# A change to a kernel

A Trainium2 kernel in raw Bass. Each change is traced through the code before it is run; then its result is given, and at the end why.

## The inputs

The reference program's inputs, by name, type and shape:

~~~text
L0_attn_hidden_states: float32 [8, 256, 256]
L0_attn_wq: float32 [256, 2048]
L0_attn_wk: float32 [256, 512]
L0_attn_wv: float32 [256, 512]
L0_attn_wo: float32 [2048, 256]
L0_attn_query_scale: float32 [128]
L0_attn_key_scale: float32 [128]
L0_ffn_Wg: float32 [8, 256, 256]
L0_ffn_Wu: float32 [8, 256, 256]
L0_ffn_Wd: float32 [8, 256, 256]
L0_ffn_Ga: float32 [2, 256, 64]
L0_ffn_Gb: float32 [2, 64, 256]
L0_ffn_Ua: float32 [2, 256, 64]
L0_ffn_Ub: float32 [2, 64, 256]
L0_ffn_Da: float32 [2, 256, 64]
L0_ffn_Db: float32 [2, 64, 256]
L0_ffn_Wr: float32 [256, 8]
L0_ffn_temperature: float32 [1]
L0_c: float32 [8, 256]
L0_wmod: float32 [256, 1536]
~~~

## The kernel

This version passes the check below. Parts that the changes do not touch are left out, as marked.

~~~python
from contextlib import ExitStack
import numpy as np
import concourse.bass as bass
from concourse import mybir
F32 = mybir.dt.float32
F32R = mybir.dt.float32r
ALU = mybir.AluOpType
ACT = mybir.ActivationFunctionType
AX_X = mybir.AxisListType.X
P = 128
B, S, E = 8, 256, 256
H, KV, D = 16, 4, 128
G = H // KV
WIN, CAP, EPS = 128, 50.0, 1e-6
LN_EPS = 1e-5
NE, F, R, NL = 8, 256, 64, 2
TT = S // P
KT = E // P
NT = B * TT
SLOTS = H // 2
QKV = (2 * KV + H) * D
CHUNK = 512
CHUNKS = QKV // CHUNK
CENTER = 1.0 / np.e
LOWER, UPPER = 0.5 - float(np.log(4.0 / 3.0)), 0.5
SCALE = 1.0 / float(np.sqrt(D)) / CAP
ORDER = (NL, NL + 1, *range(NL), *range(NL + 2, NE))
LOW = {e: n for e, n in enumerate(ORDER) if n < NL}
WK, WQ, WV = 0, (1, 2, 4, 5), 3
PROJ = [("k", 0, 0), ("k", 0, 1), ("q", 0, 0), ("q", 0, 1), ("v", 0, 0), ("q", 1, 0),
        ("q", 1, 1), ("v", 0, 1), ("q", 2, 0), ("q", 2, 1), ("q", 3, 0), ("q", 3, 1)]
NP = len(PROJ)
ROT = [u for u in PROJ if u[0] != "v"]
NR = len(ROT)
NQ = NR - TT
RING = 4
SLOT_PROJ = [[(0, 8)], [(0, 9), (0, 10)], [(0, 11)], [(1, 0), (1, 1)], [(1, 2)], [(1, 3), (1, 4)], [(1, 5)], [(1, 6), (1, 7)]]
SLOT_TURN = [[(0, 5)], [(0, 6)], [(0, 7)], [(0, 8), (0, 9)], [(1, 0)], [(1, 1), (1, 2)], [(1, 3)], [(1, 4)]]
ALL = B * SLOTS
FIRST, LAST = -3, ALL + 1
FIRST_PROJ = {-3: (0, 1), -2: (2, 3), -1: (4, 5), 0: (6, 7), 1: (8, 9), 2: (10, 11)}
FIRST_TURN = {-2: (0, 1), -1: (2, 3), 0: (4,), 1: (5,), 2: (6, 7), 3: (8, 9)}
LOADS = [("w", 0), ("w", 1), ("w", 3), ("w", 2), ("w", 4), ("w", 5), ("o", 0), ("o", 1), ("o", 2), ("o", 3)]
SLOT_SPLIT = {-3: [2], -2: [3], -1: [4], 0: [5], 1: [6], 3: [7], 5: [8], 7: [9]}
RAW_RING = 3
LATE = NT // 4 - 1
TILES = [(e, n) for e in range(2) for n in range(LATE)] + [(0, LATE), (1, LATE)] + [(e, n) for e in range(2, NE) for n in range(NT // 4)]
FIRST_OF = {e: min(m for m, tile in enumerate(TILES) if tile[0] == e) for e in range(NE)}
LAST_OF = {e: max(m for m, tile in enumerate(TILES) if tile[0] == e) for e in range(NE)}
SLOT_UP = {59: [0], 60: [1], 61: [2], 62: [3], 63: [4], 64: [5, 6], 65: [7]}
SLOT_DOWN = {61: [0], 62: [1], 63: [2], 64: [3], 65: [4, 5]}
NEXT = 4
SMOOTH = 14
SLOT_H2 = {56: [0], 57: [1], 59: [2, 4], 60: [3, 5], 63: [6]}
SLOT_EXPERT = {57: [(0, 0)], 58: [(0, 1)], 60: [(0, 2)], 62: [(1, 0), (1, 1)], 63: [(1, 2)]}
SLOT_ROUTE = {59: [0], 60: [1, 2]}
LATE_ROUTE = {NEXT + 1: [0], NEXT + 2: [1, 2]}
LOW_STEPS = {NEXT + 1: [0], NEXT + 2: [1, 2], NEXT + 4: [3], NEXT + 5: [4, 5]}
EXPERT_STEPS = {FIRST_OF[e] - 1 if e == 2 else FIRST_OF[e] - 2: [e] for e in range(2, NE)}
TOKENS = (slice(0, 4 * LATE), slice(4 * LATE, NT))
STEPS = 28
BATCH_OF_H2 = [b for s in sorted(SLOT_H2) for b in SLOT_H2[s]] + [B - 1]
SHARED = 60
def rot_of(p):
    return ROT.index(PROJ[p])
def live(s):
    return 0 <= s < ALL
def units_of(s):
    b, i = divmod(s, SLOTS)
    first = [(0, p) for p in FIRST_PROJ.get(s, ())]
    return first + [(b + later, p) for later, p in SLOT_PROJ[i] if 0 < b + later < B]
def turns_of(s):
    b, i = divmod(s, SLOTS)
    first = [(0, r) for r in FIRST_TURN.get(s, ())]
    return first + [(b + later, r) for later, r in SLOT_TURN[i] if 0 < b + later < B]
def turns_h(s):
    b, i = divmod(s, SLOTS)
    return i == 2 and 0 <= b < B - 1
def second(s, place):
    b, i = divmod(s, SLOTS)
    return b - 1 if i == place and 1 <= b < B else None
def turn_list():
    order = [(("h", 0), 0)]
    for s in range(FIRST, LAST + 1):
        here = [("o", s - 2)] if live(s - 2) else []
        here += [("h", s // SLOTS + 1)] if turns_h(s) else []
        here += [("r", b, r) for b, r in turns_of(s)]
        here += [("h2", second(s, 5))] if second(s, 5) is not None else []
        here += [("l", second(s, 6))] if second(s, 6) is not None else []
        for key in here:
            order.append((key, 0 if s > SHARED else (order[-1][1] + 1) % 2))
    return order + [(("h2", B - 1), 0), (("l", B - 1), 0)]
TURN_LIST = turn_list()
TURN = {key: n for n, (key, bank) in enumerate(TURN_LIST)}
def bank_of(key):
    return TURN_LIST[TURN[key]][1]
def before(n, bank):
    found = [key for key, used in TURN_LIST[:n] if used == bank]
    return found[-1] if found else None
def up_pair(g):
    return 0 if g < 2 * LATE else (g + 1) % 2
def down_bank(d):
    return 0 if d < 4 else d % 2
def last_with(kind, n):
    return max((g for g in range(n) if kind(g) == kind(n)), default=None)
def down_before(d):
    m, half = divmod(d, 2)
    return max((2 * w + half for w in range(m) if TILES[w][1] == TILES[m][1]), default=None)
def build(nc, a, out):
    ctx = ExitStack()
    at = [-(-nc.sbuf_base // 32) * 32]
    def place(name, shape, dt, offset):
        return nc.alloc_sbuf_tensor_at(name, shape, dt, offset=offset)
    def sb(name, shape, dt=F32):
        offset = at[0]
        at[0] += -(-4 * int(np.prod(shape[1:])) // 32) * 32
        return place(name, shape, dt, offset)
    def ps(name, shape):
        return ctx.enter_context(nc.psum_tensor(name, shape, F32))
    def sem(name):
        return ctx.enter_context(nc.semaphore(name))
    with ctx:
# ... lines 123 to 141 left out
        ssq = sb("ssq", [P, 2, 4])
# ... lines 143 to 181 left out
        sq = sb("sq", [P, 2, 4, D])
# ... lines 183 to 191 left out
        BLOCK, HALF = 4 * KT * CHUNK, 4 * 6 * F
# ... lines 193 to 207 left out
        EARLY = 4 * LATE
# ... lines 209 to 215 left out
        def raw_w(c):
            kind, n = LOADS[c]
            return raw_p[:, n] if kind == "w" else raw_o[:, n % RAW_RING]
        wmod_sb = x_all[:, TT:TT + 6 * KT, :].rearrange("p (k j) e -> p k (j e)", k=KT)
        grow, gabs, gsgn, gfin = (spare[0:B, n, :] for n in range(4))
        gates_dram = nc.dram_tensor("gate_rows_dram", (B, 2 * E), F32, kind="Internal").ap()
# ... lines 222 to 261 left out
        square_ready = sem("square_ready")
        summed = sem("summed")
        rotated = sem("rotated")
        root_ready = sem("root_ready")
# ... lines 266 to 340 left out
            def gate(b):
                sp.dma_start(gates_a[:, b % 2, :], gates_dram[b, 0:E].unsqueeze(0).broadcast_to([P, E])).then_inc(gates_in[b % 2], 16)
            def expert(e):
                sp.dma_start(raw_e[:, e % 2], a["we"][:, e]).then_inc(expert_in[e % 2], 16)
# ... lines 345 to 367 left out
        def _(pe):
            def three(dst, hi, lo, w_h, w_l, first, last):
                pe.matmul(dst, hi, w_h, start=first, stop=False, skip_group_check=True)
                pe.matmul(dst, hi, w_l, start=False, stop=False, skip_group_check=True)
                return pe.matmul(dst, lo, w_h, start=False, stop=last, skip_group_check=True)
# ... lines 373 to 398 left out
            def turn_h(b):
                bank = bank_of(("h", b))
                if b == 0:
                    pe.wait_ge(ident_in, 16)
                bank_free(TURN[("h", b)], bank)
                pe.wait_ge(ln_done, 2 * b + 2)
                for k in range(KT):
                    for t in range(TT):
                        mm = pe.transpose(ps_turn[:, bank, k * S + t * P:k * S + (t + 1) * P], xn[:, t, k * P:(k + 1) * P], ident[:])
                mm.then_inc(h_turned, 1)
            def turn_rows(b, r):
                bank = bank_of(("r", b, r))
                bank_free(TURN[("r", b, r)], bank)
                pe.wait_ge(rows_ready, NR * b + r + 1)
                for i in range(4):
                    mm = pe.transpose(ps_turn[:, bank, i * P:(i + 1) * P], rows[:, (NR * b + r) % RING, i, :], ident[:])
                mm.then_inc(rope_turned, 1)
            def turn_o(s):
                bank = bank_of(("o", s))
                bank_free(TURN[("o", s)], bank)
                pe.wait_ge(o_rows_ready, TT * s + TT)
                for t in range(TT):
                    for h in range(2):
                        mm = pe.transpose(ps_turn[:, bank, (2 * t + h) * P:(2 * t + h + 1) * P], o_rows[:, t, h, :], ident[:])
                mm.then_inc(o_turned, 1)
            def project(b, p):
                kind, g, t = PROJ[p]
                u = NP * b + p
                if u >= 2:
                    b2, p2 = divmod(u - 2, NP)
                    if PROJ[p2][0] == "v":
                        pe.wait_ge(v_ready, TT * b2 + PROJ[p2][2] + 1)
                    else:
                        pe.wait_ge(rotated, NR * b2 + rot_of(p2) + 1)
                pe.wait_ge(h_split, b + 1)
                c = WK if kind == "k" else WV if kind == "v" else WQ[g]
                if b == 0:
                    pe.wait_ge(w_lo_done, LOADS.index(("w", c)) + 1)
                for k in range(KT):
                    mm = three(ps_proj[:, u % 2, :], h_hi[:, k, t * P:(t + 1) * P], h_lo[:, k, t * P:(t + 1) * P],
                               w_hi[:, c, k, :], w_lo[:, c, k, :], k == 0, k == KT - 1)
                mm.then_inc(proj_ready, 1)
            def scores(s):
                b, i = divmod(s, SLOTS)
                g, pair = divmod(i, 2)
                pe.wait_ge(q_split, NQ * b + 2 + 2 * g)
                pe.wait_ge(k_split, TT * b + TT)
                if s:
                    pe.wait_ge(exp_done, s)
                for t in range(TT):
                    q = slice(2 * pair, 2 * pair + 2)
                    mm = three(ps_s[:, t, :], kT_hi[b % 2][:, t, g, :], kT_lo[b % 2][:, t, g, :],
                               qT_hi[g % 2][:, q, :].rearrange("p h s -> p (h s)"),
                               qT_lo[g % 2][:, q, :].rearrange("p h s -> p (h s)"), True, True)
                mm.then_inc(scores_ready, 1)
            def weighted(s, t):
                b, i = divmod(s, SLOTS)
                pe.wait_ge(masked, 2 * s + 2)
                if s or t:
                    pe.wait_ge(o_rows_ready, TT * s + t)
                if i == 0:
                    pe.wait_ge(v_ready, TT * b + TT)
                if s == 0 and t == 0:
                    pe.wait_ge(mod_ready, 4)
                for h in range(2):
                    for k in range(TT):
                        at = (2 * k + h) * S + t * P
                        mm = pe.matmul(ps_o[:, h * (D + 1):(h + 1) * (D + 1)], probs[:, s % 2, at:at + P],
                                       vaug[b % 2][:, k, i // 2, :], start=(h == 0 and k == 0), stop=(k == TT - 1),
                                       skip_group_check=True)
                mm.then_inc(pv_ready, 1)
            def out_proj(s):
                b, pair = divmod(s, SLOTS)
                pe.wait_ge(o_split, s + 1)
                if pair == 0:
                    pe.wait_ge(y_gated, b) if b else pe.wait_ge(gate_rows, 1)
                if b == 0:
                    pe.wait_ge(w_lo_done, LOADS.index(("o", pair // 2)) + 1)
                for t in range(TT):
                    for h in range(2):
                        mm = three(ps_y[:, t * E:(t + 1) * E], oT_hi[:, t, h, :], oT_lo[:, t, h, :],
                                   wo_hi[:, 2 * pair + h, :], wo_lo[:, 2 * pair + h, :],
                                   pair == 0 and t == 0 and h == 0, pair == SLOTS - 1 and h == 1)
                if pair == SLOTS - 1:
                    mm.then_inc(y_ready, 1)
            def turn_h2(b):
                bank = bank_of(("h2", b))
                bank_free(TURN[("h2", b)], bank)
                pe.wait_ge(ln2_done, TT * b + TT)
                for k in range(KT):
                    for t in range(TT):
                        mm = pe.transpose(ps_turn[:, bank, k * S + t * P:k * S + (t + 1) * P], xn[:, t, k * P:(k + 1) * P], ident[:])
                mm.then_inc(h2_turned, 1)
            def router_logits(b):
                bank = bank_of(("l", b))
                bank_free(TURN[("l", b)], bank)
                pe.wait_ge(h2_mod, 2 * b + 2)
                pe.wait_ge(small_in, 48)
                for t in range(TT):
                    for k in range(KT):
                        mm = pe.matmul(ps_turn[:, bank, t * NE:(t + 1) * NE], h2f[b][:, k, t * P:(t + 1) * P], wr[:, k, :],
                                       start=(t == 0 and k == 0), stop=(k == KT - 1), skip_group_check=True)
                mm.then_inc(logits_ready, 1)
            def up(g):
                m, f = divmod(g, 2)
                e, n = TILES[m]
                if m == FIRST_OF[e]:
                    pe.wait_ge(we_split, 3 * e + 2)
                if e == 0:
                    pe.wait_ge(h2_split, 1 + max(BATCH_OF_H2.index(b) for b in (2 * n, 2 * n + 1)))
                pair = up_pair(g)
                if (was := last_with(up_pair, g)) is not None:
                    pe.wait_ge(mid_done, was + 1)
                elif pair == 0:
                    pe.wait_ge(rotated, NR * B)
                else:
                    pe.wait_ge(exp_done, ALL)
                for dst, w0 in ((ps_g[pair], 0), (ps_u[pair], 2)):
                    for k in range(KT):
                        mm = three(dst, we_hi[e % 2][:, w0 + k, f * P:(f + 1) * P], we_lo[e % 2][:, w0 + k, f * P:(f + 1) * P],
                                   h2_hi[n][:, k, :], h2_lo[n][:, k, :], k == 0, k == KT - 1)
                    mm.then_inc(gu_ready, 1)
            def down(d):
                m, half = divmod(d, 2)
                e, n = TILES[m]
                bank = down_bank(d)
                pe.wait_ge(we_split, 3 * e + 3)
                pe.wait_ge(mid_split, 2 * m + 2)
                if (was := last_with(down_bank, d)) is not None:
                    pe.wait_ge(acc_done, 2 * was + 2)
                elif bank == 0:
                    bank_free(len(TURN_LIST), 1)
                else:
                    pe.wait_ge(o_rows_ready, TT * ALL)
                for t in range(2):
                    at_t = slice((2 * half + t) * P, (2 * half + t + 1) * P)
                    for f in range(2):
                        mm = three(ps_d[bank][:, t * E:(t + 1) * E], mid_hi[:, m % 2, f, at_t], mid_lo[:, m % 2, f, at_t],
                                   we_hi[e % 2][:, 4 + f, :], we_lo[e % 2][:, 4 + f, :], t == 0 and f == 0, f == 1)
                mm.then_inc(down_ready, 1)
# ... lines 539 to 546 left out
                    pe.wait_ge(we_added, i - 1)
                for k in range(KT):
                    mm = pe.matmul((ps_y[:], ps_turn[:, 0, :])[i % 2][:, k * F:(k + 1) * F], lowA[:, e, m3, k * P:(k + 1) * P],
                                   lowB[:, e, m3, :], start=(k == 0), stop=True, skip_group_check=True)
                mm.then_inc(low_ready, 1)
            def slot(s):
                units, turns = units_of(s), turns_of(s)
                if live(s):
                    scores(s)
                if live(s - 2):
                    turn_o(s - 2)
                if turns_h(s):
                    turn_h(s // SLOTS + 1)
                if live(s - 1):
                    weighted(s - 1, 0)
                for bb, p in units[:1]:
                    project(bb, p)
                for g in SLOT_UP.get(s, ())[:1]:
                    up(g)
                if live(s - 1):
                    weighted(s - 1, 1)
                for bb, r in turns[:1]:
                    turn_rows(bb, r)
                for bb, p in units[1:]:
                    project(bb, p)
                for bb, r in turns[1:]:
                    turn_rows(bb, r)
                if (b2 := second(s, 5)) is not None:
                    turn_h2(b2)
                if (b2 := second(s, 6)) is not None:
                    router_logits(b2)
                for d in SLOT_DOWN.get(s, ()):
                    down(d)
                if live(s - 2):
                    out_proj(s - 2)
                for g in SLOT_UP.get(s, ())[1:]:
                    up(g)
            def keep_busy(count):
                for _ in range(count):
                    pe.matmul(ps_s[:, 1, 0:P], probs[:, 0, 0:P], probs[:, 0, 0:P], start=True, stop=True, skip_group_check=True)
            pe.wait_ge(zeroed, 1)
            keep_busy(8)
            pe.wait_ge(silu_c, 1)
            pe.wait_ge(wmod_in[0], 16)
            modulation_columns(ps_s[:, 0, :], (0, 1))
# ... lines 592 to 622 left out
        def _(act):
# ... lines 624 to 636 left out
            def modulate(b):
                bank = bank_of(("h", b))
                act.wait_ge(h_turned, b + 1)
                if b:
                    act.wait_ge(h_split, b)
                for k in range(KT):
                    act.activation(hf[:, k, :], ps_turn[:, bank, k * S:(k + 1) * S], ACT.Identity,
                                   bias=modc[:, b, k:k + 1], scale=modc[:, b, 2 + k:3 + k]).then_inc(h_mod, 1)
            def h_head(b):
                act.wait_ge(h_mod, 2 * b + 2)
                if b:
                    act.wait_ge(proj_ready, NP * b)
                act.activation(h_hi[:], hf[:], ACT.Copy).then_inc(h_hi_done, 1)
            def square(b, p):
                u = NP * b + p
                act.wait_ge(proj_ready, u + 1)
                if PROJ[p][0] == "v":
                    t = PROJ[p][2]
                    if b >= 2:
                        act.wait_ge(pv_ready, TT * SLOTS * (b - 1))
                    if b == 0:
                        act.wait_ge(prologue_done, 3)
                    act.activation(vaug[b % 2][:, t, :, 0:D], ps_proj[:, u % 2, :].rearrange("p (h d) -> p h d", h=KV),
                                   ACT.Copy).then_inc(v_ready, 1)
                else:
                    n = NR * b + rot_of(p)
                    if n >= 2:
                        act.wait_ge(summed, n - 1)
                    act.activation(sq[:, n % 2].rearrange("p h d -> p (h d)"), ps_proj[:, u % 2, :], ACT.Square).then_inc(square_ready, 1)
            def k_head(b, r):
                bank = bank_of(("r", b, r))
# ... lines 668 to 674 left out
            def q_head(b, r):
                kind, g, t = ROT[r]
                bank = bank_of(("r", b, r))
                act.wait_ge(rope_turned, NR * b + r + 1)
                if (group := 4 * b + g) >= 2:
                    act.wait_ge(scores_ready, 2 * group - 2)
                act.activation(qT_hi[g % 2][:, :, t * P:(t + 1) * P], ps_turn[:, bank, :].rearrange("p (h q) -> p h q", h=4),
                               ACT.Copy).then_inc(q_hi, 1)
            def turned(b, r):
                if ROT[r][0] == "k":
                    k_head(b, r)
                else:
                    q_head(b, r)
            def soft(s):
                act.wait_ge(scores_ready, s + 1)
                act.activation(ps_s[:], ps_s[:], ACT.Tanh).then_inc(tanh_done, 1)
            def expo(s):
                act.wait_ge(tanh_done, s + 1)
                if s >= 2:
                    act.wait_ge(pv_ready, TT * (s - 1))
                act.activation(probs[:, s % 2, :], ps_s[:].rearrange("p k n -> p (k n)"), ACT.Exp, scale=CAP).then_inc(exp_done, 1)
            def o_head(s):
                bank = bank_of(("o", s))
                act.wait_ge(o_turned, s + 1)
                act.activation(oT_hi[:].rearrange("p t h q -> p (t h q)"), ps_turn[:, bank, :], ACT.Copy).then_inc(o_hi, 1)
            def modulate2(b):
                bank = bank_of(("h2", b))
                act.wait_ge(h2_turned, b + 1)
                if b == 0:
                    act.wait_ge(mod_ready, 4)
                for k in range(KT):
                    act.activation(h2f[b][:, k, :], ps_turn[:, bank, k * S:(k + 1) * S], ACT.Identity,
                                   bias=modc[:, b, 4 + k:5 + k], scale=modc[:, b, 6 + k:7 + k]).then_inc(h2_mod, 1)
            def h2_head(b):
                act.wait_ge(h2_mod, 2 * b + 2)
                act.wait_ge(proj_ready, NP * (B - 1) + 8)
                act.activation(h2_hi[b // 2][:, :, b % 2 * S:(b % 2 + 1) * S], h2f[b][:], ACT.Copy).then_inc(h2_hi_done, 1)
            def split_e(e, m3):
# ... lines 713 to 717 left out
                if e == 0:
                    act.wait_ge(pv_ready, TT * SLOTS * (B - 1))
                elif e == 1:
                    act.wait_ge(proj_ready, NP * B)
# ... lines 722 to 725 left out
                act.activation(we_hi[e % 2][:, sl, :], raw_e[:, e % 2, sl, :], ACT.Copy).then_inc(we_hi_done, 1)
            def gate_of(g):
                f, pair = g % 2, up_pair(g)
                act.wait_ge(gu_ready, 2 * g + 1)
                if g >= 2:
                    act.wait_ge(mid_done, g - 1)
                if g < SMOOTH:
                    act.activation(silu[:, f, :], ps_g[pair], ACT.Tanh, scale=0.5).then_inc(silu_done, 1)
                else:
                    act.activation(silu[:, f, :], ps_g[pair], ACT.Silu).then_inc(silu_done, 1)
# ... lines 736 to 745 left out
                    act.activation(r_b[:, tt, :], r_a[:, tt, :], ACT.Exp, scale=-1.0).then_inc(router_act, 1)
                else:
                    act.wait_ge(router, base + 9)
                    act.activation(r_w[:, tt, :], r_c[:, tt, :], ACT.Exp, scale=-1.0 / 0.1).then_inc(router_act, 1)
                    act.activation(r_fb[:, tt, :], r_c[:, tt, :], ACT.Exp, scale=-1.0 / 0.3).then_inc(router_act, 1)
            def slot(s):
                units, turns = units_of(s), turns_of(s)
                if live(s):
                    soft(s)
                if live(s - 2):
                    o_head(s - 2)
                if turns_h(s):
                    modulate(s // SLOTS + 1)
                if live(s):
                    expo(s)
                for bb, p in units[:1]:
                    square(bb, p)
                for bb, r in turns[:1]:
                    turned(bb, r)
                for bb, p in units[1:]:
                    square(bb, p)
                for bb, r in turns[1:]:
                    turned(bb, r)
                for g in SLOT_UP.get(s, ())[:1]:
                    gate_of(g)
                if (b2 := second(s, 5)) is not None:
                    modulate2(b2)
                if turns_h(s):
                    h_head(s // SLOTS + 1)
                for b2 in SLOT_H2.get(s, ()):
                    h2_head(b2)
                for e, m3 in SLOT_EXPERT.get(s, ()):
                    split_e(e, m3)
                for g in SLOT_UP.get(s, ())[:1]:
                    mid_head(g)
                for c in SLOT_SPLIT.get(s, ()):
                    split_w(c)
                for stage in SLOT_ROUTE.get(s, ()):
# ... lines 784 to 821 left out
        def _(dve):
            def norm_stats(b):
                dve.wait_ge(x_in[0] if b == 0 else x_in[1], 16)
                if b:
                    dve.wait_ge(ln_rstd, b)
                for t in range(TT):
                    dve.bn_stats(stats[:, t, :], x_all[:, TT * b + t, :]).then_inc(ln_dve, 1)
                dve.wait_ge(ln_dve, 4 * b + 2)
                if b:
                    dve.wait_ge(ln_done, 2 * b)
                for t in range(TT):
                    dve.bn_aggr(mv[:, t, :], stats[:, t, :]).then_inc(ln_dve, 1)
            def norm_rows(b):
                dve.wait_ge(ln_rstd, b + 1)
                if b:
                    dve.wait_ge(h_turned, b)
                if b > 2:
                    dve.wait_ge(h2_turned, b - 2)
                for t in range(TT):
                    dve.tensor_scalar(xn[:, t, :], x_all[:, TT * b + t, :], mv[:, t, 0:1], rstd[:, t:t + 1],
                                      ALU.subtract, ALU.mult).then_inc(ln_done, 1)
            def split_w(c):
                kind, n = LOADS[c]
                lo, hi = (w_lo[:, n], w_hi[:, n]) if kind == "w" else (
                    v[:, 4 * n:4 * n + 4, :].rearrange("p (k h) e -> p k (h e)", k=KT) for v in (wo_lo, wo_hi))
                dve.wait_ge(w_hi_done, c + 1)
                dve.tensor_tensor(lo, raw_w(c), hi, ALU.subtract).then_inc(w_lo_done, 1)
            def h_tail(b):
                dve.wait_ge(h_hi_done, b + 1)
                dve.tensor_tensor(h_lo[:], hf[:], h_hi[:], ALU.subtract).then_inc(h_split, 1)
            def rotate(b, p):
                if PROJ[p][0] == "v":
                    return
                n = NR * b + rot_of(p)
                t = PROJ[p][2]
                src = ps_proj[:, (NP * b + p) % 2, :].rearrange("p (h d) -> p h d", h=4).unsqueeze(1).broadcast_to([P, 2, 4, D])
                if b == 0:
                    dve.wait_ge(cs_in, 16)
                dve.wait_ge(square_ready, n + 1)
                if n >= 2:
                    dve.wait_ge(root_ready, n - 1)
                dve.tensor_reduce(ssq[:, n % 2, :], sq[:, n % 2], AX_X, ALU.add).then_inc(summed, 1)
                if n >= 2:
                    dve.wait_ge(rows_ready, n - 1)
                dve.tensor_tensor(prod[:, n % 2], src, cs[:, t].unsqueeze(2).broadcast_to([P, 2, 4, D]), ALU.mult).then_inc(rotated, 1)
            def inverse(b, p):
                if PROJ[p][0] == "v":
                    return
                n = NR * b + rot_of(p)
                dve.wait_ge(eps_added, n + 1)
                dve.reciprocal(rnorm[:, n % 2, :], roote[:, n % 2, :]).then_inc(rnorm_ready, 1)
            def turned_tail(b, r):
                kind, g, t = ROT[r]
                bank = bank_of(("r", b, r))
                src = ps_turn[:, bank, :].rearrange("p (h q) -> p h q", h=4)
                if kind == "k":
                    dve.wait_ge(k_hi, TT * b + r + 1)
                    dve.scalar_tensor_tensor(kT_lo[b % 2][:, r], src, kcol[:, 0:1], kT_hi[b % 2][:, r],
                                             ALU.mult, ALU.subtract).then_inc(k_split, 1)
                else:
                    q = slice(t * P, (t + 1) * P)
                    dve.wait_ge(q_hi, NQ * b + r - TT + 1)
                    dve.tensor_tensor(qT_lo[g % 2][:, :, q], src, qT_hi[g % 2][:, :, q], ALU.subtract).then_inc(q_split, 1)
            def normalise(s, t):
                o = ps_o[:, 0:2 * (D + 1)].rearrange("p (h d) -> p h d", h=2)
                dve.wait_ge(pv_ready, TT * s + t + 1)
                dve.reciprocal(rden[:, t, :], o[:, :, D]).then_inc(rden_done, 1)
                dve.wait_ge(rden_done, TT * s + t + 1)
                if s:
                    dve.wait_ge(o_turned, s)
                dve.tensor_tensor(o_rows[:, t], o[:, :, 0:D], rden[:, t, :].unsqueeze(2).broadcast_to([P, 2, D]),
                                  ALU.mult).then_inc(o_rows_ready, 1)
            def o_tail(s):
                bank = bank_of(("o", s))
                dve.wait_ge(o_hi, s + 1)
                dve.tensor_tensor(oT_lo[:].rearrange("p t h q -> p (t h q)"), ps_turn[:, bank, :],
                                  oT_hi[:].rearrange("p t h q -> p (t h q)"), ALU.subtract).then_inc(o_split, 1)
            def residual(b):
                dve.wait_ge(gates_in[b % 2], 16 * (b // 2 + 1))
                dve.wait_ge(y_ready, b + 1)
                ga = gates_a[:, b % 2, :].unsqueeze(1).broadcast_to([P, TT, E])
                dve.tensor_tensor(ygated[:], ps_y[:].rearrange("p (t e) -> p t e", t=TT), ga, ALU.mult).then_inc(y_gated, 1)
                dve.wait_ge(y_gated, b + 1)
                xb = x_all[:, TT * b:TT * b + TT, :]
                dve.tensor_tensor(xb, xb, ygated[:], ALU.add).then_inc(x_updated, 1)
                dve.wait_ge(x_updated, b + 1)
                for t in range(TT):
                    dve.bn_stats(stats2[:, t, :], x_all[:, TT * b + t, :]).then_inc(x2_stats, 1)
            def aggregate(b):
                dve.wait_ge(x2_stats, 2 * b + 2)
                for t in range(TT):
                    dve.bn_aggr(mv2[:, TT * b + t, :], stats2[:, t, :]).then_inc(x2_aggr, 1)
            def gate_values():
# ... lines 915 to 917 left out
                dve.wait_ge(gate_rows, 3)
                dve.tensor_scalar(gsgn, gsgn, -1.0, None, ALU.add).then_inc(gate_rows, 1)
                dve.wait_ge(gate_rows, 4)
                dve.scalar_tensor_tensor(gfin, gabs, 0.25, gsgn, ALU.max, ALU.mult).then_inc(gate_rows, 1)
            def second_rows(b):
                dve.wait_ge(ln2_rstd, b + 1)
                dve.wait_ge(h_turned, min(b + 3, B))
                for t in range(TT):
                    tt = TT * b + t
                    dve.tensor_scalar(xn[:, t, :], x_all[:, tt, :], mv2[:, tt, 0:1], rstd2[:, tt:tt + 1],
                                      ALU.subtract, ALU.mult).then_inc(ln2_done, 1)
            def read_logits(b):
                bank = bank_of(("l", b))
                dve.wait_ge(logits_ready, b + 1)
                dve.tensor_copy(r_log[:, TT * b:TT * b + TT, :],
                                ps_turn[:, bank, 0:TT * NE].rearrange("p (t e) -> p t e", e=NE)).then_inc(logits_read, 1)
            def h2_tail(b):
                cols = slice(b % 2 * S, (b % 2 + 1) * S)
                dve.wait_ge(h2_hi_done, 1 + BATCH_OF_H2.index(b))
                dve.tensor_tensor(h2_lo[b // 2][:, :, cols], h2f[b][:], h2_hi[b // 2][:, :, cols], ALU.subtract).then_inc(h2_split, 1)
            def fold(i):
# ... lines 939 to 943 left out
                dve.tensor_tensor(raw_e[:, e % 2, sl, :], (ps_y[:], ps_turn[:, 0, :])[i % 2].rearrange("p (k f) -> p k f", k=2),
                                  raw_e[:, e % 2, sl, :], ALU.add).then_inc(we_added, 1)
            def split_e(e, m3):
                sl = slice(2 * m3, 2 * m3 + 2)
# ... lines 948 to 950 left out
            def product(g):
                f, pair = g % 2, up_pair(g)
                dve.wait_ge(gu_ready, 2 * g + 2)
                dve.wait_ge(silu_done, g + 1)
                if g >= 2:
                    dve.wait_ge(mid_split, g - 1)
                if g < SMOOTH:
                    dve.scalar_tensor_tensor(mid[:, f, :], silu[:, f, :], 1.0, ps_g[pair], ALU.add, ALU.mult).then_inc(smooth_done, 1)
                    dve.wait_ge(smooth_done, g + 1)
                    dve.tensor_tensor(mid[:, f, :], ps_u[pair], mid[:, f, :], ALU.mult).then_inc(mid_done, 1)
                else:
                    dve.tensor_tensor(mid[:, f, :], ps_u[pair], silu[:, f, :], ALU.mult).then_inc(mid_done, 1)
            def mid_tail(g):
                m, f = divmod(g, 2)
                dve.wait_ge(mid_hi_done, g + 1)
                if g < SMOOTH:
                    dve.scalar_tensor_tensor(mid_lo[:, m % 2, f, :], mid[:, f, :], 0.5, mid_hi[:, m % 2, f, :],
                                             ALU.mult, ALU.subtract).then_inc(mid_split, 1)
                else:
                    dve.tensor_tensor(mid_lo[:, m % 2, f, :], mid[:, f, :], mid_hi[:, m % 2, f, :], ALU.subtract).then_inc(mid_split, 1)
            def accumulate(d):
# ... lines 972 to 976 left out
                for t in range(2):
# ... lines 978 to 980 left out
                    if (was := down_before(d)) is None:
                        dve.tensor_scalar(acc[n][:, at_t, :], src, w, None, ALU.mult).then_inc(acc_done, 1)
                    else:
                        dve.wait_ge(acc_done, 2 * was + t + 1)
                        dve.scalar_tensor_tensor(acc[n][:, at_t, :], src, w, acc[n][:, at_t, :], ALU.mult, ALU.add).then_inc(acc_done, 1)
            def finish(n):
                dve.wait_ge(acc_done, 4 * (len(TILES) - 3 + n))
# ... lines 988 to 992 left out
                dve.wait_ge(final_mul, 2 * n + 2)
                dve.tensor_tensor(acc[n][:], acc[n][:], x_all[:, 4 * n:4 * n + 4, :], ALU.add).then_inc(final_add, 1)
            count = [0]
            def route(part, stage):
# ... lines 997 to 1000 left out
                def step(instruction):
                    count[0] += 1
                    instruction.then_inc(router, 1)
                    dve.wait_ge(router, count[0])
                def per_tile(v):
                    return sums[:, v, :].unsqueeze(2).broadcast_to([P, width, NE])
# ... lines 1007 to 1020 left out
                else:
# ... lines 1022 to 1027 left out
                    if part == 0:
                        dve.wait_ge(rope_turned, NR * B)
                    step(dve.tensor_tensor(gt[:], fb_j, fb_e, ALU.is_gt))
                    step(dve.tensor_tensor(eq[:], fb_j, fb_e, ALU.is_equal))
# ... lines 1032 to 1041 left out
                    step(dve.tensor_reduce(sums[:, 1, :], rc, AX_X, ALU.add))
                    step(dve.tensor_scalar(sums[:, 3, :], sums[:, 1, :], 1e-8, None, ALU.max))
                    step(dve.reciprocal(sums[:, 4, :], sums[:, 3, :]))
                    step(dve.tensor_tensor(wf, rc, per_tile(4), ALU.mult))
            def slot(s, pending):
                b, i = divmod(s, SLOTS)
                units, turns = units_of(s), turns_of(s)
                if i == 2 and 1 <= b <= B:
                    residual(b - 1)
                if live(s - 1):
                    normalise(s - 1, 0)
                if live(s - 2):
                    o_tail(s - 2)
                for bb, p in pending:
                    inverse(bb, p)
                if live(s - 1):
                    normalise(s - 1, 1)
                for bb, p in units[:1]:
                    rotate(bb, p)
                for bb, r in turns[:1]:
                    turned_tail(bb, r)
                for bb, p in units[:1]:
                    inverse(bb, p)
                for bb, p in units[1:]:
                    rotate(bb, p)
                for bb, r in turns[1:]:
                    turned_tail(bb, r)
                if i == 0 and 0 <= b < B - 1:
                    norm_stats(b + 1)
                if i == 1 and 0 <= b < B - 1:
                    norm_rows(b + 1)
                if (b2 := second(s, 4)) is not None:
                    second_rows(b2)
                if (b2 := second(s, 6)) is not None:
                    read_logits(b2)
                if turns_h(s):
                    h_tail(b + 1)
                if i == 3 and b >= 1:
                    aggregate(b - 1)
                for c in SLOT_SPLIT.get(s, ()):
                    split_w(c)
                for g in SLOT_UP.get(s, ())[:1]:
                    product(g)
# ... lines 1085 to 1088 left out
                for g in SLOT_UP.get(s, ())[:1]:
                    mid_tail(g)
                for d in SLOT_DOWN.get(s, ()):
                    accumulate(d)
                for stage in SLOT_ROUTE.get(s, ()):
                    route(0, stage)
                for g in SLOT_UP.get(s, ())[1:]:
                    product(g)
                    mid_tail(g)
                return units[1:]
            norm_stats(0)
            norm_rows(0)
            dve.wait_ge(qks_in, 16)
            dve.scalar_tensor_tensor(kcol[:], qks[:, 0:1], SCALE, qks[:, 1:2], ALU.mult, ALU.mult).then_inc(prologue_done, 1)
            dve.memset(vaug[0][:, :, :, D:D + 1], 1.0).then_inc(prologue_done, 1)
            dve.memset(vaug[1][:, :, :, D:D + 1], 1.0).then_inc(prologue_done, 1)
            split_w(0)
            h_tail(0)
            split_w(1)
# ... lines 1108 to 1139 left out
        def _(pool):
            def inv_std(b):
                pool.wait_ge(ln_dve, 4 * b + 4)
                if b:
                    pool.wait_ge(ln_done, 2 * b)
                pool.tensor_tensor(veps[:], mv[:, :, 1], powers[:, 8:8 + TT], ALU.add).then_inc(veps_done, 1)
                pool.wait_ge(veps_done, b + 1)
                pool.tensor_tensor(rstd[:], veps[:], powers[:, 4:4 + TT], ALU.pow).then_inc(ln_rstd, 1)
            def inv_std2(b):
                part = slice(TT * b, TT * b + TT)
                pool.wait_ge(x2_aggr, TT * b + TT)
                pool.tensor_tensor(veps2[:, part], mv2[:, part, 1], powers[:, 8:8 + TT], ALU.add).then_inc(ln2_veps, 1)
                pool.wait_ge(ln2_veps, b + 1)
                pool.tensor_tensor(rstd2[:, part], veps2[:, part], powers[:, 4:4 + TT], ALU.pow).then_inc(ln2_rstd, 1)
            def norm_of(b, p):
                if PROJ[p][0] == "v":
                    return
                n = NR * b + rot_of(p)
                pool.wait_ge(summed, n + 1)
                if n >= 2:
                    pool.wait_ge(rnorm_ready, n - 1)
                pool.tensor_tensor(root[:, n % 2, :], ssq[:, n % 2, :], powers[:, 0:4], ALU.pow).then_inc(root_ready, 1)
                pool.wait_ge(root_ready, n + 1)
                pool.tensor_tensor(roote[:, n % 2, :], root[:, n % 2, :], powers[:, 12:16], ALU.add).then_inc(eps_added, 1)
            def unit_rows(b, p):
                if PROJ[p][0] == "v":
                    return
                n = NR * b + rot_of(p)
                turned = prod[:, n % 2, 1].rearrange("p h (a d) -> p h a d", a=2)[:, :, ::-1, :]
                whole = prod[:, n % 2, 0].rearrange("p h (a d) -> p h a d", a=2)
                pool.wait_ge(rotated, n + 1)
                pool.tensor_tensor(whole, whole, turned, ALU.add).then_inc(rot_sum, 1)
                pool.wait_ge(rot_sum, n + 1)
                pool.wait_ge(rnorm_ready, n + 1)
                if n >= RING:
                    pool.wait_ge(rope_turned, n + 1 - RING)
                pool.tensor_tensor(rows[:, n % RING], prod[:, n % 2, 0], rnorm[:, n % 2, :].unsqueeze(2).broadcast_to([P, 4, D]),
                                   ALU.mult).then_inc(rows_ready, 1)
            def apply_mask(s):
                cross = [probs[:, s % 2, at:at + 2 * S].rearrange("p (h q) -> p h q", h=2) for at in (0, 2 * S)]
                pool.wait_ge(exp_done, s + 1)
                late, early = cross[0][:, :, P:S], cross[1][:, :, 0:P]
                pool.affine_select(late, late, pattern=[[0, 2], [-1, P]], base=0, channel_multiplier=1,
                                   compare_op=ALU.is_ge, fill=zero).then_inc(masked, 1)
                pool.affine_select(early, early, pattern=[[0, 2], [1, P]], base=0, channel_multiplier=-1,
                                   compare_op=ALU.is_ge, fill=zero).then_inc(masked, 1)
            def slot(s, pending):
                b, i = divmod(s, SLOTS)
                units = units_of(s)
                if i == 1 and 0 <= b < B - 1:
                    inv_std(b + 1)
                if (b2 := second(s, 4)) is not None:
                    inv_std2(b2)
                for bb, p in pending:
                    unit_rows(bb, p)
                if live(s):
                    apply_mask(s)
                for bb, p in units[:1]:
                    norm_of(bb, p)
                    unit_rows(bb, p)
                for bb, p in units[1:]:
                    norm_of(bb, p)
                return units[1:]
            pool.memset(probs[:, 0, 0:P], 0.0).then_inc(zeroed, 1)
            zero = pool.to_reg(0.0)
            pool.wait_ge(powers_in, 16)
            inv_std(0)
            pending = []
            for s in range(FIRST, LAST + 1):
                pending = slot(s, pending)
            inv_std2(B - 1)
def tables():
# ... lines 1212 to 1225 left out
def kernel(**inputs):
# ... lines 1227 to 1229 left out
    def tiles(m, width):
        return m.reshape(-1, P, width).transpose(1, 0, 2)
# ... lines 1232 to 1251 left out
    aps = {n[3:]: nc.dram_tensor(n, x.shape, mybir.dt.from_np(x.dtype), kind="ExternalInput").ap() for n, x in arrays.items()}
    out = nc.dram_tensor("out", (P, NT, E), F32, kind="ExternalOutput").ap()
# ... lines 1254 to 1257 left out
~~~

## The check

Each version is built for the chip and then run in the instruction-level simulator with its race detector on. The run must end, and the outputs must be finite and agree with the reference within bounds. A version can fail by a data race, a semaphore race, a deadlock, NaN or inf, wrong values, a read of memory that it has not written, or a refusal by the build. The simulator fills memory that was never written with NaN and refuses most reads of bytes that still belong to an earlier tile. The race detector takes semaphore waits and drains, with what follows from them, as order. Queue order serves between TensorE's matmuls and transposes, except in the row-tile case below; on another engine it does not order a compute instruction's write after an earlier compute instruction's read, whatever the distance. It also counts as data races, when nothing orders them, two engines on one PSUM bank and 32-partition quadrant, reads included; two matmuls from different row tiles of one tiling mode into one bank and quadrant; and two Pool instructions in which different Q7 cores both read or both write the same 16 partitions, the cores being counted from each operand's start partition. A wait on an engine's compute instruction covers its earlier compute instructions. Most reads of SBUF or PSUM bytes last written under another tensor's name are refused, padding included.

## Change 1, to the kernel above

~~~diff
--- before.py
+++ after.py
@@ -35,11 +35,12 @@
 NQ = NR - TT
 RING = 4
 SLOT_PROJ = [[(0, 8)], [(0, 9), (0, 10)], [(0, 11)], [(1, 0), (1, 1)], [(1, 2)], [(1, 3), (1, 4)], [(1, 5)], [(1, 6), (1, 7)]]
-SLOT_TURN = [[(0, 5)], [(0, 6)], [(0, 7)], [(0, 8), (0, 9)], [(1, 0)], [(1, 1), (1, 2)], [(1, 3)], [(1, 4)]]
+SLOT_TURN = [[(0, 4)], [(0, 5)], [(0, 6)], [(0, 7)], [(0, 8)], [(0, 9), (1, 0)], [(1, 1), (1, 2)], [(1, 3)]]
 ALL = B * SLOTS
 FIRST, LAST = -3, ALL + 1
 FIRST_PROJ = {-3: (0, 1), -2: (2, 3), -1: (4, 5), 0: (6, 7), 1: (8, 9), 2: (10, 11)}
 FIRST_TURN = {-2: (0, 1), -1: (2, 3), 0: (4,), 1: (5,), 2: (6, 7), 3: (8, 9)}
+LAST_TURN = {ALL - 8: (4, 5), ALL - 7: (6,), ALL - 6: (7,), ALL - 5: (8, 9)}
 LOADS = [("w", 0), ("w", 1), ("w", 3), ("w", 2), ("w", 4), ("w", 5), ("o", 0), ("o", 1), ("o", 2), ("o", 3)]
 SLOT_SPLIT = {-3: [2], -2: [3], -1: [4], 0: [5], 1: [6], 3: [7], 5: [8], 7: [9]}
 RAW_RING = 3
@@ -71,8 +72,12 @@
     return first + [(b + later, p) for later, p in SLOT_PROJ[i] if 0 < b + later < B]
 def turns_of(s):
     b, i = divmod(s, SLOTS)
+    if s >= ALL - SLOTS:
+        return [(B - 1, r) for r in LAST_TURN.get(s, ())]
     first = [(0, r) for r in FIRST_TURN.get(s, ())]
     return first + [(b + later, r) for later, r in SLOT_TURN[i] if 0 < b + later < B]
+def spread(s):
+    return s in FIRST_PROJ
 def turns_h(s):
     b, i = divmod(s, SLOTS)
     return i == 2 and 0 <= b < B - 1
@@ -83,10 +88,10 @@
     order = [(("h", 0), 0)]
     for s in range(FIRST, LAST + 1):
         here = [("o", s - 2)] if live(s - 2) else []
+        here += [("r", b, r) for b, r in turns_of(s)]
         here += [("h", s // SLOTS + 1)] if turns_h(s) else []
-        here += [("r", b, r) for b, r in turns_of(s)]
-        here += [("h2", second(s, 5))] if second(s, 5) is not None else []
-        here += [("l", second(s, 6))] if second(s, 6) is not None else []
+        here += [("h2", second(s, 6))] if second(s, 6) is not None else []
+        here += [("l", second(s, 7))] if second(s, 7) is not None else []
         for key in here:
             order.append((key, 0 if s > SHARED else (order[-1][1] + 1) % 2))
     return order + [(("h2", B - 1), 0), (("l", B - 1), 0)]
@@ -553,32 +558,44 @@
                 units, turns = units_of(s), turns_of(s)
                 if live(s):
                     scores(s)
-                if live(s - 2):
-                    turn_o(s - 2)
-                if turns_h(s):
-                    turn_h(s // SLOTS + 1)
-                if live(s - 1):
-                    weighted(s - 1, 0)
-                for bb, p in units[:1]:
-                    project(bb, p)
-                for g in SLOT_UP.get(s, ())[:1]:
-                    up(g)
-                if live(s - 1):
-                    weighted(s - 1, 1)
-                for bb, r in turns[:1]:
-                    turn_rows(bb, r)
-                for bb, p in units[1:]:
-                    project(bb, p)
-                for bb, r in turns[1:]:
-                    turn_rows(bb, r)
-                if (b2 := second(s, 5)) is not None:
-                    turn_h2(b2)
-                if (b2 := second(s, 6)) is not None:
-                    router_logits(b2)
+                if spread(s):
+                    if live(s - 2):
+                        turn_o(s - 2)
+                    if live(s - 1):
+                        weighted(s - 1, 0)
+                    for bb, p in units[:1]:
+                        project(bb, p)
+                    if live(s - 1):
+                        weighted(s - 1, 1)
+                    for bb, r in turns[:1]:
+                        turn_rows(bb, r)
+                    for bb, p in units[1:]:
+                        project(bb, p)
+                    for bb, r in turns[1:]:
+                        turn_rows(bb, r)
+                else:
+                    if live(s - 1):
+                        weighted(s - 1, 0)
+                    if live(s - 2):
+                        turn_o(s - 2)
+                    for bb, r in turns:
+                        turn_rows(bb, r)
+                    if live(s - 1):
+                        weighted(s - 1, 1)
+                    for bb, p in units:
+                        project(bb, p)
+                    for g in SLOT_UP.get(s, ())[:1]:
+                        up(g)
                 for d in SLOT_DOWN.get(s, ()):
                     down(d)
                 if live(s - 2):
                     out_proj(s - 2)
+                if turns_h(s):
+                    turn_h(s // SLOTS + 1)
+                if (b2 := second(s, 6)) is not None:
+                    turn_h2(b2)
+                if (b2 := second(s, 7)) is not None:
+                    router_logits(b2)
                 for g in SLOT_UP.get(s, ())[1:]:
                     up(g)
             def keep_busy(count):
@@ -752,26 +769,35 @@
                 units, turns = units_of(s), turns_of(s)
                 if live(s):
                     soft(s)
-                if live(s - 2):
-                    o_head(s - 2)
+                if spread(s):
+                    if live(s - 2):
+                        o_head(s - 2)
+                    if live(s):
+                        expo(s)
+                    for bb, p in units[:1]:
+                        square(bb, p)
+                    for bb, r in turns[:1]:
+                        turned(bb, r)
+                    for bb, p in units[1:]:
+                        square(bb, p)
+                    for bb, r in turns[1:]:
+                        turned(bb, r)
+                else:
+                    if live(s):
+                        expo(s)
+                    if live(s - 2):
+                        o_head(s - 2)
+                    for bb, r in turns:
+                        turned(bb, r)
+                    for bb, p in units:
+                        square(bb, p)
+                for g in SLOT_UP.get(s, ())[:1]:
+                    gate_of(g)
                 if turns_h(s):
                     modulate(s // SLOTS + 1)
-                if live(s):
-                    expo(s)
-                for bb, p in units[:1]:
-                    square(bb, p)
-                for bb, r in turns[:1]:
-                    turned(bb, r)
-                for bb, p in units[1:]:
-                    square(bb, p)
-                for bb, r in turns[1:]:
-                    turned(bb, r)
-                for g in SLOT_UP.get(s, ())[:1]:
-                    gate_of(g)
-                if (b2 := second(s, 5)) is not None:
+                    h_head(s // SLOTS + 1)
+                if (b2 := second(s, 6)) is not None:
                     modulate2(b2)
-                if turns_h(s):
-                    h_head(s // SLOTS + 1)
                 for b2 in SLOT_H2.get(s, ()):
                     h2_head(b2)
                 for e, m3 in SLOT_EXPERT.get(s, ()):
@@ -849,6 +875,14 @@
             def h_tail(b):
                 dve.wait_ge(h_hi_done, b + 1)
                 dve.tensor_tensor(h_lo[:], hf[:], h_hi[:], ALU.subtract).then_inc(h_split, 1)
+            def sums(b, p):
+                if PROJ[p][0] == "v":
+                    return
+                n = NR * b + rot_of(p)
+                dve.wait_ge(square_ready, n + 1)
+                if n >= 2:
+                    dve.wait_ge(root_ready, n - 1)
+                dve.tensor_reduce(ssq[:, n % 2, :], sq[:, n % 2], AX_X, ALU.add).then_inc(summed, 1)
             def rotate(b, p):
                 if PROJ[p][0] == "v":
                     return
@@ -858,9 +892,6 @@
                 if b == 0:
                     dve.wait_ge(cs_in, 16)
                 dve.wait_ge(square_ready, n + 1)
-                if n >= 2:
-                    dve.wait_ge(root_ready, n - 1)
-                dve.tensor_reduce(ssq[:, n % 2, :], sq[:, n % 2], AX_X, ALU.add).then_inc(summed, 1)
                 if n >= 2:
                     dve.wait_ge(rows_ready, n - 1)
                 dve.tensor_tensor(prod[:, n % 2], src, cs[:, t].unsqueeze(2).broadcast_to([P, 2, 4, D]), ALU.mult).then_inc(rotated, 1)
@@ -1048,31 +1079,49 @@
                 units, turns = units_of(s), turns_of(s)
                 if i == 2 and 1 <= b <= B:
                     residual(b - 1)
-                if live(s - 1):
-                    normalise(s - 1, 0)
-                if live(s - 2):
-                    o_tail(s - 2)
-                for bb, p in pending:
-                    inverse(bb, p)
-                if live(s - 1):
-                    normalise(s - 1, 1)
-                for bb, p in units[:1]:
-                    rotate(bb, p)
-                for bb, r in turns[:1]:
-                    turned_tail(bb, r)
-                for bb, p in units[:1]:
-                    inverse(bb, p)
-                for bb, p in units[1:]:
-                    rotate(bb, p)
-                for bb, r in turns[1:]:
-                    turned_tail(bb, r)
+                if spread(s):
+                    if live(s - 1):
+                        normalise(s - 1, 0)
+                    if live(s - 2):
+                        o_tail(s - 2)
+                    for bb, p in pending:
+                        inverse(bb, p)
+                    if live(s - 1):
+                        normalise(s - 1, 1)
+                    for bb, p in units[:1]:
+                        sums(bb, p)
+                        rotate(bb, p)
+                    for bb, r in turns[:1]:
+                        turned_tail(bb, r)
+                    for bb, p in units[:1]:
+                        inverse(bb, p)
+                    for bb, p in units[1:]:
+                        sums(bb, p)
+                        rotate(bb, p)
+                    for bb, r in turns[1:]:
+                        turned_tail(bb, r)
+                else:
+                    for bb, p in pending:
+                        inverse(bb, p)
+                    if live(s - 1):
+                        normalise(s - 1, 0)
+                        normalise(s - 1, 1)
+                    if live(s - 2):
+                        o_tail(s - 2)
+                    for bb, r in turns:
+                        turned_tail(bb, r)
+                    for n, (bb, p) in enumerate(units):
+                        sums(bb, p)
+                        if n:
+                            inverse(*units[0])
+                        rotate(bb, p)
                 if i == 0 and 0 <= b < B - 1:
                     norm_stats(b + 1)
                 if i == 1 and 0 <= b < B - 1:
                     norm_rows(b + 1)
                 if (b2 := second(s, 4)) is not None:
                     second_rows(b2)
-                if (b2 := second(s, 6)) is not None:
+                if (b2 := second(s, 7)) is not None:
                     read_logits(b2)
                 if turns_h(s):
                     h_tail(b + 1)
@@ -1095,7 +1144,7 @@
                 for g in SLOT_UP.get(s, ())[1:]:
                     product(g)
                     mid_tail(g)
-                return units[1:]
+                return units[1:] if spread(s) else units[-1:]
             norm_stats(0)
             norm_rows(0)
             dve.wait_ge(qks_in, 16)
@@ -1190,16 +1239,17 @@
                     inv_std(b + 1)
                 if (b2 := second(s, 4)) is not None:
                     inv_std2(b2)
-                for bb, p in pending:
+                for bb, p in pending[:1]:
                     unit_rows(bb, p)
                 if live(s):
                     apply_mask(s)
-                for bb, p in units[:1]:
+                for bb, p in pending[1:]:
+                    unit_rows(bb, p)
+                for n, (bb, p) in enumerate(units):
                     norm_of(bb, p)
-                    unit_rows(bb, p)
-                for bb, p in units[1:]:
-                    norm_of(bb, p)
-                return units[1:]
+                    if spread(s) and n == 0:
+                        unit_rows(bb, p)
+                return units[1:] if spread(s) else units
             pool.memset(probs[:, 0, 0:P], 0.0).then_inc(zeroed, 1)
             zero = pool.to_reg(0.0)
             pool.wait_ge(powers_in, 16)
~~~

### Trace

1. The diff in order.
 - `SLOT_TURN` moves each rotated row's transpose about one slot later. `LAST_TURN` sets the turns of batch 7, and `turns_of` uses it for s >= 56. `spread(s)` is true for s = -3..2.
 - `turn_list` now gives `o`, then `r`, then `h`, then `h2` at place 6 and `l` at place 7. This changes which `ps_turn` bank each key gets.
 - PE `slot`: for spread slots the order stays near the old one. Otherwise it is `weighted(s-1,0)`, `turn_o(s-2)`, all `turn_rows`, `weighted(s-1,1)`, all projections, `up`. `turn_h`, `turn_h2` and `router_logits` follow `out_proj`.
 - ACT `slot`: otherwise `expo`, `o_head`, all `turned`, all `square`. `modulate` and `h_head` become adjacent.
 - DVE: `sums` is cut out of `rotate` and touches `sq`, `ssq`, `summed`, `root_ready`. The other branch of `slot` runs pending `inverse`, both `normalise`, `o_tail`, `turned_tail`, then sums and rotates.
 - Pool: `unit_rows` of every unit is deferred one slot outside the spread slots, and a second pending one goes after `apply_mask`.

2. `SLOT_TURN` against the producers. Projections of batch b give r0,r1 at place 3 of the batch before, r2 at 4, r3 at 5, r4 at 6, r5 at 7, then r6 at 0, r7,r8 at 1, r9 at 2. `unit_rows` runs one slot later for each. The turns are r0 at 5, r1,r2 at 6, r3 at 7, r4 at 0, r5 at 1, r6 at 2, r7 at 3, r8 at 4, r9 at 5. Every turn is at or after its rows. Are they in time for `scores`? Group 0 at place 0 needs r2,r3 (places 6,7), group 1 at place 2 needs r4,r5 (0,1), group 2 at 4 needs r6,r7 (2,3), group 3 at 6 needs r8,r9 (4,5). All lie in earlier slots.

3. Is `rows` (RING 4) overrun or blocked? `pool.wait_ge(rope_turned, n + 1 - RING)` asks for the turn of n-4. For r0 at place 4 that is r6, turned at 2; for r8 at place 2 it is r4, turned at 0; for r3 at place 6 it is r9, turned at 5. The waits are met by earlier slots.

4. `LAST_TURN`: slot 56 turns r4,r5. r5 is projected in slot 55 and its `unit_rows` is Pool's `pending[:1]` of slot 56. Slot 59 turns r8,r9; r9 is projected in 58 and has its rows in 59. `q_head` for group 31 waits `scores_ready >= 60`, reached by `scores(59)`, issued first in PE slot 59. Counts agree.

5. `sums` and `rotate`: does `ssq[:, n % 2]` get overwritten too early? `dve.wait_ge(root_ready, n - 1)` covers the Pool read of n-2. `sq[:, n % 2]` is guarded by `act.wait_ge(summed, n - 1)`. `prod[:, n % 2]` is guarded by `rows_ready >= n - 1`. In a two-unit slot, `inverse(*units[0])` sits before the second `rotate`; `rnorm` of n-2 was read by a Pool instruction ahead of `norm_of(n)`, whose `eps_added` is waited on. For a pair ending in "v", such as (6,7), n=1 still runs `inverse` for p6, and the pending v entry does nothing. In slot 2 the second unit, r9, is pending in both DVE and Pool. These hold.

6. Banks of `ps_turn`. For s <= 60 `turn_list` alternates: `(order[-1][1] + 1) % 2`. So `before(n, bank)` is the key two places back. Slot 3 is not a spread slot: `FIRST_PROJ` ends at 2. Its list is `("o", 1)`, `("r", 0, 8)`, `("r", 0, 9)`, because `FIRST_TURN[3] = (8, 9)`, and `turns_h(3)` is false. If o(1) has bank x, r8 has 1-x, and r9 has x again. Therefore `turn_rows(0, 9)` writes the bank that held o(1), and its `bank_free(TURN[("r", 0, 9)], bank)` has o(1) as predecessor.

7. Who reads that bank last? ACT `o_head(1)` reads `ps_turn[:, bank, :]` and increments `o_hi`. DVE `o_tail(1)` waits `o_hi >= 2`, reads the same bank and increments `o_split` to 2. The body of `bank_free` is left out. It passed the check before, so its wait for an "o" predecessor must cover the later reader, `o_tail`; the printed producer of that is `o_split`. The diff does not touch it.

8. Can `o_tail(1)` run before `turn_rows(0, 9)`? DVE slot 3 takes the new branch:
 - `inverse(0, 11)` from pending.
 - `normalise(2, 0)`, waiting `pv_ready >= 2*2+0+1 = 5`.
 - `normalise(2, 1)`, waiting `pv_ready >= 6`.
 - only then `o_tail(1)`.
 PE slot 3 issues `scores(3)`, `weighted(2, 0)` (`pv_ready` becomes 5), `turn_o(1)`, `turn_rows(0, 8)`, `turn_rows(0, 9)`, and only then `weighted(2, 1)`, the sole increment to 6. Other `pv_ready` increments come from later slots of the same PE stream.

9. The cycle is PE at `turn_rows(0, 9)` waiting for `o_split >= 2`; DVE at `normalise(2, 1)` waiting for `pv_ready >= 6`; and `weighted(2, 1)` queued behind the stopped PE wait. Could an earlier DVE instruction have supplied the value? `o_tail(0)` in slot 2 gives 1 only, and `o_tail(1)` has a single call, in slot 3. Before the change, `o_tail` stood between the two `normalise` calls, and PE issued `weighted(s-1, 1)` before any `turn_rows`; both of those breaks in the cycle are gone from the new branch.

10. Does PE reach that point? `turn_o(1)` needs `o_rows_ready >= 4`, given by `normalise(1, 1)` in DVE slot 2, a spread slot. `turn_rows(0, 8)` needs r8's rows, made in Pool slot 2. `scores(3)` needs `exp_done >= 3`, from ACT slot 2. Slots -3..2 keep the old relative order of these calls. So the stop at slot 3 is reached. Later slots of the same shape (5 and 6 of each batch, with two turns after `o`) would repeat it.

11. Other moves in brief. `turn_h` after `out_proj` has its readers `modulate` after `turned` in ACT, matching the list order. `h2` at place 6 and `l` at place 7 agree in PE, ACT and DVE. `second_rows` at place 4 still precedes `turn_h2`.

12. Weighing: the single inference is what the unseen `bank_free` waits for. Were it weaker than `o_tail`, a PSUM race would replace the hang, but that would already have been a fault in the passing kernel. The forecast is a deadlock in slot 3 among PE and DVE, on every schedule.

Verdict before the run: it deadlocks (chance of passing: 4 in 100).

### Result

The version deadlocked.

~~~text
DeadlockException: Deadlock detected!
simulate(): machine quiescent with 6 timeline(s) still parked — deadlock:
  Core 0: DVE waits for PE, PE waits for DVE.
  Core 0: DVE is stuck at I-7851 (Reciprocal, kernel.py:919): pv_ready (Sem163) is 5 and must be >= 6. PE I-551 (Matmult, kernel.py:471) would add 1, but comes 9 instructions after I-541, where PE is stuck; 122 more instructions would add to it.
  Core 0: PE is stuck at I-541 (EventSemaphore, just before kernel.py:419): o_split (Sem168) is 1 and must be >= 2. DVE I-7856 (TensorTensor, kernel.py:928) would add 1, but comes 3 instructions after I-7851, where DVE is stuck; 62 more instructions would add to it.
  Core 0: PL is stuck at I-10668 (EventSemaphore, just before kernel.py:1210): summed (Sem146) is 10 and must be >= 11. DVE I-7863 (TensorReduce, kernel.py:885) would add 1, but comes 7 instructions after I-7851, where DVE is stuck; 69 more instructions would add to it.
  Core 0: ACT is stuck at I-6234 (EventSemaphore, just before kernel.py:698): rope_turned (Sem153) is 9 and must be >= 10. PE I-545 (Matmult, kernel.py:419) would add 1, but comes 4 instructions after I-541, where PE is stuck; 70 more instructions would add to it.
  Core 0: SP is stuck at I-172 (DMACopy, kernel.py:344): gate_rows (Sem127) is 1 and must be >= 5. DVE I-7898 (TensorScalarPtr, kernel.py:947) would add 1, but comes 28 instructions after I-7851, where DVE is stuck; 3 more instructions would add to it.
~~~

## Trying a fix

Step 9 found this fault. PE at I-541 has o_split 1 and needs 2; DVE at I-7851 has pv_ready 5 and needs 6. A repair must put `o_tail(s - 2)` before `normalise(s - 1, 1)` again; this keeps the new PE order and serves every two-turn slot.

~~~diff
--- before.py
+++ after.py
@@ -1106,7 +1106,8 @@
                     if live(s - 1):
                         normalise(s - 1, 0)
-                        normalise(s - 1, 1)
                     if live(s - 2):
                         o_tail(s - 2)
+                    if live(s - 1):
+                        normalise(s - 1, 1)
                     for bb, r in turns:
                         turned_tail(bb, r)
~~~

`o_tail(1)` needs only `turn_o(1)` and `o_head(1)`, both ahead of `turn_rows(0, 9)`, so `o_split` reaches 2 and `weighted(2, 1)` can follow. The rows of each turn come from Pool before it needs anything from `weighted(s-1, 1)`. No semaphore count or buffer changes. The remaining risk is a second fault in the moved transposes or the last slots, where left-out lines share storage; the printed waits there trace clean. Chance of passing: 85 in 100.

The patched version passed the check.

The run confirms that raising `o_split` before `normalise(s - 1, 1)` cures the cycle, and the check found no second fault behind it; the patched version was not run on a chip. It gives up the adjacent `normalise` calls. "A repair must put" is too strong: PE could issue `turns[1:]` after `weighted(s - 1, 1)`. "Needs only" omits `inverse(0, 11)` and `normalise(2, 0)`, queued ahead.

## Why change 1 failed

The rule is that a wait must not stand ahead, in its own in-order queue, of the work that its supplier needs first. Before the change two orders protected these lines: `weighted(s - 1, 1)` preceded every `turn_rows` on PE, and `o_tail` stood between the `normalise` calls on DVE. A chip would hang too: the waits come from the code, and the Trainium skill's page on debugging hangs names unsatisfiable semaphore waits as a cause.

The trace in hindsight. Steps 6 to 9 decided it and hold. Step 7 rested on the left-out `bank_free`; the message confirms its guess that PE waits on `o_split`.

Step 10 is false in one detail: "5 and 6 of each batch, with two turns after `o`". Slot 5 has one turn, since `(0, 9)` is excluded for batch 0, and slots 61 and 62 have none under `LAST_TURN`; slots 56 and 59 have two. The claims on `rows`, `ssq`, `sq` and `prod` agree with the printed waits on recount, and the patched version keeps those lines.

To carry over. When calls are reordered on several in-order queues that share two rotating banks, take a slot with two bank users after the first key. Check that the reader freeing the reused bank does not sit behind a wait for work that the writing engine issues after its reuse.
